# A change to a kernel

A Trainium2 kernel in raw Bass. Each change is traced through the code before it is run; then its result is given, and at the end why.

## The inputs

From the reference program:

~~~python
kernel_name = 'mk_vit_tower_cls_d2_tok_img1024_r4_85040b'
~~~

The reference program's inputs, by name, type and shape:

~~~text
x: float32 [32, 3, 96, 96]
cls_tok: float32 [1, 1, 256]
L0_tok_cls_token: float32 [1, 1, 256]
L0_tok_cls_pos_embedding: float32 [1, 1, 256]
L0_tok_ln1_g: float32 [768]
L0_tok_ln1_b: float32 [768]
L0_tok_W: float32 [768, 256]
L0_tok_bias: float32 [256]
L0_tok_ln2_g: float32 [256]
L0_tok_ln2_b: float32 [256]
L0_attn_w_attn: float32 [768, 256]
L0_attn_w_proj: float32 [256, 256]
L0_ffn_weight: float32 [256, 256]
L0_ffn_aux_weight1: float32 [256, 256]
L0_ffn_aux_weight2: float32 [256, 256]
L0_ffn_bias: float32 [256]
L1_attn_Wq: float32 [256, 256]
L1_attn_bq: float32 [256]
L1_attn_Wk: float32 [256, 256]
L1_attn_bk: float32 [256]
L1_attn_Wv: float32 [256, 256]
L1_attn_bv: float32 [256]
L1_attn_Wo: float32 [256, 256]
L1_attn_bo: float32 [256]
L1_attn_head_mask: float32 [16]
L1_ffn_Wg: float32 [256, 16]
L1_ffn_bg: float32 [16]
L1_ffn_W1: float32 [16, 256, 1024]
L1_ffn_b1: float32 [16, 1024]
L1_ffn_W2: float32 [16, 1024, 256]
L1_ffn_b2: float32 [16, 256]
~~~

## The kernel

This version passes the check below. Parts that the changes do not touch are left out, as marked.

~~~python
from contextlib import ExitStack
import numpy as np
import concourse.bass as bass
from concourse import mybir
F32 = mybir.dt.float32
BF16 = mybir.dt.bfloat16
U32 = mybir.dt.uint32
ALU = mybir.AluOpType
ACT = mybir.ActivationFunctionType
AX = mybir.AxisListType
NIMG, CH, IMG, PATCH, DIM = 32, 3, 96, 16, 256
HP = IMG // PATCH
SEQ = HP * HP + 2
NTOK = NIMG * SEQ
HEADS, HD = 16, 16
KC = DIM // 128
PC = CH * PATCH * PATCH // 128
TILE_IMGS = 3
TROWS = TILE_IMGS * SEQ
TILES = -(-NIMG // TILE_IMGS)
GROUP_IMGS = 6
GCOLS = GROUP_IMGS * SEQ
GROUPS = -(-NIMG // GROUP_IMGS)
PAIRS = NIMG // 2
PCOLS = 2 * SEQ
BROW = 64
PROWS = BROW + SEQ
HSTART = [0, 3, 6, 9, 12, 13]
VW = HD + 1
EXP, HID = 16, 1024
ROW = 2 * DIM + 2
HC = HID // 128
CAP = -(-NTOK // EXP)
ECOLS = 96
XNB = 3
XG = 3
SLOTS = 4
EPS = 1e-5
MAGIC = 12582912.0
NEG = -1.0e30
DROP = 65536.0
WEIGHTS = ["L0_ffn_weight", "L0_ffn_aux_weight1", "L1_attn_Wq", "L1_attn_Wk", "L1_attn_Wv", "L1_attn_Wo"]
INS = ["x", "cls_tok", "L0_tok_cls_token", "L0_tok_cls_pos_embedding", "L0_tok_ln1_g", "L0_tok_ln1_b",
# ... lines 44 to 47 left out
def constants():
# ... lines 49 to 67 left out
    pos = np.tile(one, (TILE_IMGS, 1)).astype(np.float32)
# ... lines 69 to 72 left out
def rows(t):
    return min(TROWS, NTOK - t * TROWS)
def cols(t):
    return slice(t * TROWS, t * TROWS + rows(t))
def gcols(g):
    return slice(g * GCOLS, min((g + 1) * GCOLS, NTOK))
def bc(ap, axis, n):
    v = ap.unsqueeze(axis)
    shape = list(v.shape)
    shape[axis] = n
    return v.to_broadcast(shape)
VB_ON = ("pool", "act")
PAIR, TILE = 10.0, 15.0
AFTER = {"tok": -70, "tokn": 8, "lns0": 9, "lnx0": 14, "lnt0": 20, "qk0": 0.5, "qk1": 0.2, "km": -9, "s": 0, "pt": 12, "vb": 8, "pv": 21, "ot": 33, "v": -8,
         "proj": 33.5, "lns": 0.1, "lnx": 4, "lnt": 9, "ffn": 13, "ffnr": 20, "log": 13, "cnt": 18, "scat": 24, "layer": 160}
VB_ON = ("act", "act")
LATER = {"dve": {}, "act": {}, "pool": {}, "pe": {}, "sp": {}}
def order(engine):
# ... lines 91 to 97 left out
    for l in range(2):
# ... lines 99 to 101 left out
        for t in range(TILES):
            b = z + PAIR * last(t) + A["proj"]
            at += [(z + PAIR * (TILE_IMGS * t // 2) + A["v"], "v", l, t), (b, "proj", l, t)]
            for after, norm in ((0, 1), (A["ffnr"], 2)) if l == 0 else ((0, 3),):
                at += [(b + after + A["lns"], "lns", norm, t), (b + after + A["lnx"], "lnx", norm, t), (b + after + A["lnt"], "lnt", norm, t)]
            at += [(b + A[kind], kind, 0, t) for kind in (("ffn", "ffnr") if l == 0 else ("log", "cnt", "scat"))]
        if l == 0:
            for g in range(GROUPS):
                at.append((PAIR * last(min(2 * g + 1, TILES - 1)) + A["proj"] + A["ffnr"] + A["lnt"] + A["qk1"], "qk", 1, g))
    at.sort(key=lambda a: a[0] + LATER[engine].get(a[1], 0))
    return [a[1:] for a in at]
def tower(nc, i, k, out):
# ... lines 114 to 116 left out
    for task in tasks:
        if task[0] in ("tok", "lnt", "ot", "proj", "ffn", "log", "cnt", "v"):
            uses[task] = n
            n += 1
# ... lines 121 to 130 left out
    for engine in LATER:
# ... lines 132 to 137 left out
    xbuf = nc.dram_tensor("expert_in", [NTOK, ROW], F32, kind="Internal").ap()
    with ExitStack() as ctx:
        def sb(name, shape, dt=F32):
            return ctx.enter_context(nc.sbuf_tensor(name, shape, dt))
        def sem(name):
            return ctx.enter_context(nc.semaphore(name))
        def carve(arena, sizes):
            at, found = 0, []
            for s in sizes:
                found.append(arena[:, at:at + s])
                at += s
            return found
        XW = CH * PATCH * IMG
        early = sb("early", [128, 2 * XW + PC * NTOK + PC * DIM + 3 * KC * DIM])
        x0, xn0, xT_, tws_, temp_ = carve(early, [XW, XW, PC * NTOK, PC * DIM, 3 * KC * DIM])
        a1T, wT, fB = [v.rearrange("p (k n) -> p k n", k=KC) for v in carve(temp_, [KC * DIM] * 3)]
        xT = xT_.rearrange("p (k n) -> p k n", k=PC)
        tokWg = tws_.rearrange("p (f c n) -> p f c n", f=2, c=CH)
# ... lines 156 to 162 left out
        P = P_.rearrange("p (b h n) -> p b h n", b=2, h=HEADS)
# ... lines 164 to 168 left out
        proj_nat = nat_[:, 3 * KC * DIM:4 * KC * DIM].rearrange("p (o n) -> p o n", o=KC)
        nat = {w: nat_[:, (4 + j) * KC * DIM:(5 + j) * KC * DIM].rearrange("p (o n) -> p o n", o=KC) for j, w in enumerate(WEIGHTS)}
        a2 = nat_[:, 10 * KC * DIM:11 * KC * DIM].rearrange("p (o n) -> p o n", o=KC)
        tokW = mid[:, 11 * KC * DIM:11 * KC * DIM + PC * DIM].rearrange("p (f c n) -> p f c n", f=2, c=CH)
# ... lines 173 to 186 left out
        xe = xe_.rearrange("p (e n) -> p e n", e=EXP)
        xeT = xeT_.rearrange("p (e k n) -> p e k n", e=EXP, k=KC)
        hT = hT_.rearrange("p (b c n) -> p b c n", b=2, c=HC)
        ysb = ysb_.rearrange("p (b n) -> p b n", b=2)
        b2B = b2B_.rearrange("p (b n) -> p b n", b=2)
        tokens = sb("tokens", [TROWS, TILES, ROW])
        h, xnd = tokens[:, :, 0:DIM], tokens[:, :, DIM:2 * DIM]
        ids = sb("ids", [TROWS, TILES])
        xnT = sb("xnT", [128, KC, NTOK])
        vt = sb("vt", [TROWS, 2, DIM])
        v3 = sb("v3", [TROWS, 2 * TILE_IMGS, DIM])
        xn = sb("xn", [TROWS, XNB, DIM])
        fv = sb("fv", [TROWS, 2, DIM])
        qkvT = sb("qkvT", [128, KC, 3 * DIM])
        projT = sb("projT", [128, KC, DIM])
        ffnW = sb("ffnW", [128, KC, DIM])
        wqkvT = sb("wqkvT", [128, KC, 3 * DIM])
        woT = sb("woT", [128, KC, DIM])
        gateW = sb("gateW", [128, KC, EXP])
        b1T = sb("b1T", [128, EXP * HC])
        ident = sb("ident", [128, 128])
        ones = sb("ones", [128, 128])
        headm = sb("headm", [128, 8])
        blockm = sb("blockm", [TROWS, HEADS])
        causb = sb("causb", [128, 8 * SEQ], BF16)
        identb = sb("identb", [128, PROWS], BF16)
        upto = sb("upto", [TROWS, TROWS])
        iota = sb("iota", [TROWS, EXP])
        addA = sb("addA", [TROWS, DIM])
        kinds = sb("kinds", [TROWS, 3])
        g2B = sb("g2B", [TROWS, DIM])
        biasB = sb("biasB", [TROWS, DIM])
        fbB = sb("fbB", [TROWS, DIM])
        boB = sb("boB", [TROWS, DIM])
        bv = sb("bv", [128, KC])
        hmB = sb("hmB", [128, HEADS])
        hm = sb("hm", [128, KC])
        hmh = sb("hmh", [128, KC, HEADS // KC])
        bgB = sb("bgB", [TROWS, EXP])
        bq = sb("bq", [128, KC])
        bk = sb("bk", [128, KC])
        g1 = sb("g1", [128, 2, CH])
        be1 = sb("be1", [128, 2, CH])
        mhalf = sb("mhalf", [128, 1])
        asum = sb("asum", [128, 2])
        qs = sb("qs", [128, 8])
        st = sb("st", [TROWS, 2, 6])
        mv = sb("mv", [TROWS, 5 * TILES, 2])
        rs = sb("rs", [TROWS, 5 * TILES, 1])
        mx = sb("mx", [PROWS, 2, HEADS])
        rec = sb("rec", [PROWS, 2, HEADS])
        lg = sb("lg", [TROWS, 2, EXP])
        top = sb("top", [TROWS, 2, 8])
        ti = sb("ti", [TROWS, 2, 8], U32)
        nmx = sb("nmx", [TROWS, 2])
        ex = sb("ex", [TROWS, EXP])
        se = sb("se", [TROWS, TILES])
        idf = sb("idf", [TROWS, TILES])
        oh = sb("oh", [TROWS, TILES, EXP])
        ohs = sb("ohs", [TROWS, 2, EXP])
        ohc = sb("ohc", [TROWS, EXP])
        pos = sb("pos", [TROWS, 2])
        drop = sb("drop", [TROWS, 1])
        slotf = sb("slotf", [TROWS, 1])
        sloti = sb("sloti", [TROWS, TILES], U32)
        idx = sb("idx", [CAP, 2], U32)
        bank = [ctx.enter_context(nc.psum_tensor(f"bank{b}", [128, 1024], F32)) for b in range(4)]
        Sp = bank[0][:, :].rearrange("p (f n) -> p f n", f=2)
        PTp = bank[1][:, :].rearrange("p (f n) -> p f n", f=2)
        Op = bank[2][:, 512:1024]
        G = [bank[3][:, 0:512], bank[3][:, 512:1024], bank[2][:, 0:512]]
        ring = [bank[b][:, 512 * f:512 * f + 512] for b in range(3) for f in range(2)]
        Hp = [bank[0][:, :].rearrange("p (f n) -> p f n", f=2), bank[1][:, :].rearrange("p (f n) -> p f n", f=2)]
        Yp = [G[2], Op]
        l_ident, l_tab, l_x, l_nat, l_tok, l_bias, l_zero = (
            sem("l_ident"), sem("l_tab"), [[sem(f"l_x{u}{c}") for c in range(CH)] for u in range(2)],
            [sem(f"l_nat{j}") for j in range(4)], sem("l_tok"), sem("l_bias"), sem("l_zero"))
        zeroed, consts, causal_ready, xstats, xrstd, xnorm_dve, xnorm_act = (
            sem("zeroed"), sem("consts"), sem("causal_ready"), sem("xstats"), sem("xrstd"), sem("xnorm_dve"), sem("xnorm_act"))
        ring_full = [sem(f"ring_full{b}") for b in range(6)]
        ring_free = [sem(f"ring_free{b}") for b in range(6)]
        asum_ready, quant_ready, tokw_ready, bias_ready, tables_ready, start_done = (
            sem("asum_ready"), sem("quant_ready"), sem("tokw_ready"), sem("bias_ready"), sem("tables_ready"), sem("start_done"))
        g_full, g_free = [sem(f"g_full{b}") for b in range(3)], [sem(f"g_free{b}") for b in range(3)]
        mv_ready, rs_ready, xn_ready = sem("mv_ready"), sem("rs_ready"), sem("xn_ready")
        km_ready, vb_ready = sem("km_ready"), sem("vb_ready")
        v_spread = [sem("v_spread0"), sem("v_spread1")]
        s_full, p_ready, p_exp, pt_full, pt_ready = sem("s_full"), sem("p_ready"), sem("p_exp"), sem("pt_full"), sem("pt_ready")
        o_full, on_ready = sem("o_full"), sem("on_ready")
        bo_added, tanh_ready, neg_ready, oh_ready, se_ready = (
            sem("bo_added"), sem("tanh_ready"), sem("neg_ready"), sem("oh_ready"), sem("se_ready"))
        slots_ready, pos_ready, scattered, pad_zero, ohs_ready = sem("slots_ready"), sem("pos_ready"), sem("scattered"), sem("pad_zero"), sem("ohs_ready")
        xe_loaded, rest_loaded = [sem(f"xe_loaded{j}") for j in range(-(-EXP // XG))], sem("rest_loaded")
        xe_full, xe_free = [sem("xe_full0"), sem("xe_full1")], [sem("xe_free0"), sem("xe_free1")]
        w1_here, w2_here = [sem(f"w1_here{s}") for s in range(SLOTS)], [sem(f"w2_here{s}") for s in range(SLOTS)]
        w1_used = [sem(f"w1_used{s}") for s in range(SLOTS)]
        hid_full, hid_act, hid_dve = [[sem(f"{n}{b}") for b in range(2)] for n in ("hid_full", "hid_act", "hid_dve")]
        y_full, y_taken, r_ready, r_stored, b2_here = [[sem(f"{n}{b}") for b in range(2)] for n in ("y_full", "y_taken", "r_ready", "r_stored", "b2_here")]
        stored = sem("stored")
        dve_done, act_done, pool_done = sem("dve_done"), sem("act_done"), sem("pool_done")
        def chain(eng, s):
            count = [0]
            def link(ins):
                count[0] += 1
                ins.then_inc(s, 1)
                eng.wait_ge(s, count[0])
            return link
        def x_uses(half):
            return [("x", half, kc, w3) for w3 in range(2) for kc in range(PC)]
        start = ([("T", "qkv0"), ("T", "qkv1"), ("T", "qkv2"), ("T", "proj"), ("sum",)] + x_uses(0)
                 + [("T", WEIGHTS[1]), ("T", WEIGHTS[0]), ("T", WEIGHTS[2]), ("bias",)] + x_uses(1)
                 + [("T", WEIGHTS[3]), ("T", WEIGHTS[4]), ("T", WEIGHTS[5]), ("b1",), ("fB",), ("bo",), ("fW",)])
        x_first = [("x", half, 0, 0) for half in range(2)]
        start_at = {u: n for n, u in enumerate(start)}
        on_dve = {("T", "qkv1"), ("T", "proj"), ("sum",), ("T", WEIGHTS[2]), ("bias",), ("T", WEIGHTS[3]), ("T", WEIGHTS[5]), ("fB",), ("bo",)}
        ring_total = [len([1 for n in range(len(start)) if n % 6 == b]) for b in range(6)]
        T_dst = {"qkv0": qkvT[:, :, 0:DIM], "qkv1": qkvT[:, :, DIM:2 * DIM], "qkv2": qkvT[:, :, 2 * DIM:], "proj": projT[:, :, :],
                 WEIGHTS[1]: a1T, WEIGHTS[0]: wT, WEIGHTS[2]: wqkvT[:, :, 0:DIM], WEIGHTS[3]: wqkvT[:, :, DIM:2 * DIM],
                 WEIGHTS[4]: wqkvT[:, :, 2 * DIM:], WEIGHTS[5]: woT[:, :, :]}
        T_src = {"qkv0": attn_nat[:, 0:2, :], "qkv1": attn_nat[:, 2:4, :], "qkv2": attn_nat[:, 4:6, :], "proj": proj_nat, **nat}
        T_load = {"qkv0": 0, "qkv1": 0, "qkv2": 0, "proj": 0, WEIGHTS[0]: 1, WEIGHTS[1]: 1, WEIGHTS[2]: 2, WEIGHTS[3]: 2, WEIGHTS[4]: 3, WEIGHTS[5]: 3}
        T_count = [4 * 16, 3 * 16, 2 * 16, 2 * 16]
        xs = [x0, x1]
        xv = [v[0:96, :].rearrange("p (r w q) -> p r w q", r=CH * PATCH, w=HP) for v in xs]
        xnv = [v[0:96, :].rearrange("p (w n) -> p w n", w=HP) for v in (xn0, x0)]
        def empty_ring(eng, op, link, u):
            n = start_at[u]
            b = n % 6
            eng.wait_ge(ring_full[b], n // 6 + 1)
            if u[0] == "T":
                d = T_dst[u[1]]
                scale = 0.25 if u[1] == WEIGHTS[2] else 1.0
                ins = op(d, ring[b].rearrange("p (k n) -> p k n", k=KC), scale)
            elif u[0] == "b1":
                ins = op(b1T[:, :], ring[b][:, 0:128], 1.0)
            elif u[0] in ("fB", "fW"):
                ins = op(fB if u[0] == "fB" else ffnW[:, :, :], ring[b].rearrange("p (k n) -> p k n", k=KC), 1.0)
            elif u[0] == "x":
                _, half, kc, w3 = u
                d = xT[:, kc, half * 16 * SEQ:(half + 1) * 16 * SEQ].rearrange("p (b s) -> p b s", s=SEQ)[:, :, 2:SEQ]
                d = d.rearrange("p b (y w) -> p b y w", w=HP)[:, :, :, 3 * w3:3 * w3 + 3]
                ins = op(d, ring[b][:, 0:288].rearrange("p (w b y) -> p b y w", w=3, y=HP), 1.0)
            ins.then_inc(ring_free[b], 1)
        def v_spread_count(u):
            return sum(16 * 3 * (rows(v % TILES) // SEQ) for v in range(u % 2, u + 1, 2))
        def values_in(eng, l, n):
            m = l * PAIRS + n + 1
            t = l * TILES + (2 * n + 1) // TILE_IMGS
            for u in (t - 1, t):
                if u >= 0:
                    eng.wait_ge(v_spread[u % 2], v_spread_count(u))
            if m > 3:
                eng.wait_ge(o_full, m - 3)
            return m
        def g_use(n):
            return n % 3, n // 3
        def emptied(eng, n):
            b, g = g_use(n)
            eng.wait_ge(g_free[b], g + 1)
        out_rows = out.rearrange("b s n -> (b s) n")
        block = ctx.enter_context(nc.Block())
        @block.sync
        def _(sp):
            sp.dma_start(ident[:, :], k["k_ident"]).then_inc(l_ident, 16)
            def images(u):
                for c in range(CH):
                    sp.dma_start(xs[u][0:96, c * PATCH * IMG:(c + 1) * PATCH * IMG],
                                 i["x"][16 * u:16 * u + 16, c].rearrange("b (y r) w -> b y (r w)", y=HP)).then_inc(l_x[u][c], 16)
            images(0)
            sp.dma_start(attn_nat, i["L0_attn_w_attn"].rearrange("(o p) n -> p o n", p=128)).then_inc(l_nat[0], 16)
            sp.dma_start(proj_nat, i["L0_attn_w_proj"].rearrange("(o p) n -> p o n", p=128)).then_inc(l_nat[0], 16)
            sp.dma_start(b1n, i["L1_ffn_b1"].rearrange("e (c p) -> (e c) p", p=128)).then_inc(l_nat[0], 16)
            sp.dma_start(causf, k["k_causal"]).then_inc(l_nat[0], 16)
            images(1)
            for j, names in ((1, ["L0_ffn_weight", "L0_ffn_aux_weight1", "L0_ffn_aux_weight2"]), (2, WEIGHTS[2:4]), (3, WEIGHTS[4:6])):
                for w in names:
                    sp.dma_start(a2 if w == "L0_ffn_aux_weight2" else nat[w], i[w].rearrange("(o p) n -> p o n", p=128)).then_inc(l_nat[j], 16)
            sp.wait_ge(zeroed, 1)
            sp.dma_start(xbuf[0:10 * TROWS, :].rearrange("(t p) n -> p t n", p=TROWS), bc(empty[:, :], 1, 10)).then_inc(l_zero, 16)
            sp.dma_start(xbuf[10 * TROWS:NTOK, :], empty[0:rows(10), :]).then_inc(l_zero, 16)
            pieces = 0
            for kind, l, n in order("sp"):
                if kind == "tok" and n == TILES - 1:
                    emptied(sp, uses[(kind, l, n)])
                    sp.wait_ge(start_done, 2)
                elif kind == "v":
                    m = l * TILES + n + 1
                    emptied(sp, uses[(kind, l, n)])
                    pairs = l * PAIRS + ((TILE_IMGS * (n - 1) - 1) // 2 + 1 if n >= 2 else 0)
                    if pairs:
                        sp.wait_ge(vb_ready, pairs)
                    for a in range(rows(n) // SEQ):
                        for j in range(3):
                            sp.dma_start(v3[j * SEQ:(j + 1) * SEQ, (TILE_IMGS * n + a) % (2 * TILE_IMGS), :], vt[a * SEQ:(a + 1) * SEQ, (m - 1) % 2, :]).then_inc(v_spread[(m - 1) % 2], 16)
                    if l == 1 and pieces < 2 * SLOTS:
                        s = pieces // 2
                        if pieces % 2 == 0:
                            sp.dma_start(w1s[s], i["L1_ffn_W1"][s].rearrange("(k p) n -> p k n", p=128)).then_inc(w1_here[s], 16)
                        else:
                            sp.dma_start(w2s[s], i["L1_ffn_W2"][s].rearrange("(c p) n -> p c n", p=128)).then_inc(w2_here[s], 16)
                        pieces += 1
            for t in range(TILES):
                emptied(sp, uses[("proj", 1, t)])
                sp.dma_start(out_rows[cols(t), :], h[0:rows(t), t, :]).then_inc(stored, 16)
            sp.wait_ge(scattered, 16 * TILES)
            for j in range(-(-EXP // XG)):
                e0, e1 = XG * j, min(XG * j + XG, EXP)
                sp.dma_start(xe[0:CAP, e0:e1, DIM:2 * DIM], xbuf[e0 * CAP:e1 * CAP, DIM:2 * DIM].rearrange("(e p) n -> p e n", p=CAP)).then_inc(xe_loaded[j], 16)
            with nc.allow_non_contiguous_dma(reason="two words of each token's row"):
                for part in (slice(0, DIM), slice(2 * DIM, ROW)):
                    sp.dma_start(xe[0:CAP, :, part], xbuf[:, part].rearrange("(e p) n -> p e n", p=CAP)).then_inc(rest_loaded, 16)
            with sp.Fori(1, EXP // SLOTS) as it:
                for s in range(SLOTS):
                    sp.wait_ge(w1_used[s], it)
                    sp.dma_start(w1s[s], i["L1_ffn_W1"][bass.ds(it * SLOTS + s, 1)].rearrange("e (k p) n -> p (e k) n", p=128)).then_inc(w1_here[s], 16)
                    sp.wait_ge(y_full[s % 2], it * (SLOTS // 2) + s // 2 - 1)
                    sp.dma_start(w2s[s], i["L1_ffn_W2"][bass.ds(it * SLOTS + s, 1)].rearrange("e (c p) n -> p (e c) n", p=128)).then_inc(w2_here[s], 16)
        @block.gpsimd
        def _(pool):
            link = chain(pool, pool_done)
            eng = nc.gpsimd
            eng.memset(mhalf[:, :], -0.5)
            eng.memset(ones[:, :], 1.0).then_inc(consts, 1)
            pool.dma_start(tokW.rearrange("p f c n -> p f (c n)"), i["L0_tok_W"].rearrange("(f p c) n -> p f (c n)", f=2, c=CH)).then_inc(l_tok, 16)
            with nc.allow_non_contiguous_dma(reason="small vectors laid over partitions"):
# ... lines 412 to 419 left out
            def patch_scales(u):
                pool.wait_ge(xstats, u + 1)
                link(eng.tensor_scalar(xrs[:, u, :], xmv[:, u, :, 1], EPS, None, ALU.add))
                link(eng.tensor_tensor(xrs[:, u, :], xrs[:, u, :], mhalf[0:96, :].to_broadcast([96, HP]), ALU.pow))
                link(eng.tensor_tensor(xnb[:, u, :], xrs[:, u, :], xmv[:, u, :, 0], ALU.mult))
                eng.tensor_scalar(xnb[:, u, :], xnb[:, u, :], -1.0, None, ALU.mult).then_inc(xrstd, 1)
            patch_scales(0)
            patch_scales(1)
            pool.wait_ge(l_bias, 16 * 21)
            link(eng.tensor_tensor(clsB[:, 1, :], clsB[:, 1, :], clsB[:, 2, :], ALU.add))
            for v, c in ((l2bB, 0), (clsB[:, 0, :], 1), (clsB[:, 1, :], 2)):
# ... lines 431 to 490 left out
            def results(b):
                eng.indirect_dma_start(out=out_rows, out_offset=bass.IndirectOffsetOnAxis(ap=idx[:, b:b + 1], axis=0), in_=ysb[0:CAP, b, :],
                                       in_offset=None, bounds_check=NTOK - 1, oob_is_err=False).then_inc(r_stored[b], 16)
# ... lines 494 to 505 left out
        def _(pe):
            mm, tr = nc.tensor.matmul, nc.tensor.transpose
            pe.wait_ge(l_ident, 16)
            for u in start:
# ... lines 510 to 513 left out
                if u[0] == "T":
                    pe.wait_ge(l_nat[T_load[u[1]]], T_count[T_load[u[1]]])
                    for kc in range(KC):
                        for oc in range(KC):
                            ins = tr(ring[b][:, kc * DIM + oc * 128:kc * DIM + oc * 128 + 128], T_src[u[1]][:, oc, kc * 128:kc * 128 + 128], ident[:, :])
                elif u[0] == "b1":
                    ins = tr(ring[b][:, 0:128], b1n, ident[:, :])
                elif u[0] == "sum":
                    pe.wait_ge(asum_ready, 1)
                    pe.wait_ge(consts, 1)
                    ins = mm(ring[b][:, 0:2], ones[:, :], asum[:, :], start=True, stop=True)
                elif u[0] == "fB":
                    pe.wait_ge(ring_free[start_at[("T", WEIGHTS[1])] % 6], start_at[("T", WEIGHTS[1])] // 6 + 1)
                    for ic in range(KC):
                        for kc in range(KC):
                            ins = mm(ring[b][:, ic * DIM:(ic + 1) * DIM], a1T[:, kc, ic * 128:ic * 128 + 128], a2[:, kc, :], start=kc == 0, stop=kc == KC - 1)
                elif u[0] == "fW":
                    for d in (("fB",), ("T", WEIGHTS[0])):
                        pe.wait_ge(ring_free[start_at[d] % 6], start_at[d] // 6 + 1)
                    for ic in range(KC):
                        for kc in range(KC):
                            ins = mm(ring[b][:, ic * DIM:(ic + 1) * DIM], wT[:, kc, ic * 128:ic * 128 + 128], fB[:, kc, :], start=kc == 0, stop=kc == KC - 1)
                elif u[0] == "bias":
                    pe.wait_ge(l_tok, 48)
                    for j in range(PC):
                        f, c = j % 2, j // 2
                        ins = mm(ring[b][0:TROWS, 0:DIM], be1[:, f, c:c + 1].to_broadcast([128, TROWS]), tokW[:, f, c, :], start=j == 0, stop=j == PC - 1)
                elif u[0] == "bo":
                    pe.wait_ge(ring_free[start_at[("T", WEIGHTS[5])] % 6], start_at[("T", WEIGHTS[5])] // 6 + 1)
                    for kc in range(KC):
                        ins = mm(ring[b][0:TROWS, 0:DIM], bv[:, kc:kc + 1].to_broadcast([128, TROWS]), woT[:, kc, :], start=kc == 0, stop=kc == KC - 1)
# ... lines 545 to 554 left out
            def take(n):
                b, m = g_use(n)
                if m:
                    pe.wait_ge(g_free[b], m)
                elif b == 2:
                    pe.wait_ge(ring_free[4], ring_total[4])
                return G[b], g_full[b]
            done = {"v": 0, "s": 0, "pt": 0, "pv": 0, "ot": 0, "lnt": 0}
            for kind, l, n in order("pe"):
                done[kind] = done.get(kind, 0) + 1
                m = done[kind]
                if kind == "tok":
                    if n == 0:
                        pe.wait_ge(tokw_ready, 1)
                        for b in range(6):
                            at = [start_at[u] for u in x_uses(1) if start_at[u] % 6 == b][-1]
                            pe.wait_ge(ring_free[b], at // 6 + 1)
                    ps, full = take(uses[(kind, l, n)])
# ... lines 573 to 646 left out
                elif kind == "ot":
# ... lines 648 to 651 left out
                    ins.then_inc(full, 1)
                elif kind == "proj":
                    for p in range(TILE_IMGS * n // 2, min((TILE_IMGS * n + 2) // 2, PAIRS - 1) + 1):
                        emptied(pe, uses[("ot", l, p)])
# ... lines 656 to 676 left out
            def transpose(j):
                pe.wait_ge(xe_loaded[j], 16)
                if j >= 2:
                    pe.wait_ge(xe_free[j % 2], j // 2)
                for e in range(XG * j, min(XG * j + XG, EXP)):
                    for kc in range(KC):
                        at = ((e - XG * j) * KC + kc) * CAP
                        ins = tr(G[j % 2][:, at:at + CAP], xe[0:CAP, e, DIM + kc * 128:DIM + kc * 128 + 128], ident[0:CAP, 0:CAP])
                ins.then_inc(xe_full[j % 2], 1)
            def transposed(j):
                pe.wait_ge(xe_free[j % 2], j // 2 + 1)
# ... lines 688 to 729 left out
        def _(act):
            link = chain(act, act_done)
            eng = nc.scalar
            for d, v in ((biasB[:, :], i["L0_tok_bias"]), (g2B[:, :], i["L0_tok_ln2_g"]), (l2bB, i["L0_tok_ln2_b"]),
# ... lines 734 to 737 left out
                         (bgB[:, :], i["L1_ffn_bg"])):
                act.dma_start(d, v.partition_broadcast(d.shape[0])).then_inc(l_bias, 16)
            for d, v in ((kinds, "k_kinds"), (addA, "k_pos"), (headm, "k_head"), (blockm, "k_block"), (upto, "k_upto"), (iota, "k_iota"), (ids, "k_ids")):
                act.dma_start(d[:, :], k[v]).then_inc(l_bias, 16)
            with nc.allow_non_contiguous_dma(reason="small vectors laid over partitions"):
                for d, v in ((bq, "L1_attn_bq"), (bk, "L1_attn_bk"), (bv, "L1_attn_bv")):
                    act.dma_start(d[:, :], i[v].rearrange("(k p) -> p k", p=128)).then_inc(l_bias, 16)
            act.dma_start(gateW[:, :, :], i["L1_ffn_Wg"].rearrange("(k p) n -> p k n", p=128)).then_inc(l_bias, 16)
            def copy(d, s, scale):
                return eng.activation(d, s, ACT.Copy, scale=scale)
            for u in start:
                if u == x_first[0]:
                    act.wait_ge(xrstd, 1)
                    for w in range(1, HP, 2):
                        eng.activation(xnv[0][:, w, :].rearrange("p (r q) -> p r q", q=PATCH), xv[0][:, :, w, :], ACT.Identity,
                                       bias=xnb[:, 0, w:w + 1], scale=xrs[:, 0, w:w + 1]).then_inc(xnorm_act, 1)
                if u not in on_dve:
                    empty_ring(act, copy, link, u)
            act.wait_ge(ring_free[0], 1)
# ... lines 757 to 759 left out
            for kind, l, n in order("act"):
# ... lines 761 to 767 left out
                elif kind == "qk":
                    width = gcols(n).stop - gcols(n).start
                    for j, d in ((0, qT), (1, kT)):
# ... lines 771 to 774 left out
                        else:
                            for oc in range(KC):
                                ins = eng.activation(d[:, oc, gcols(n)], G[b][:, oc * width:(oc + 1) * width], ACT.Identity, bias=(bk if j else bq)[:, oc:oc + 1])
                        ins.then_inc(g_free[b], 1)
                elif kind == "v":
# ... lines 780 to 797 left out
                    if m > 2:
                        act.wait_ge(o_full, m - 2)
                    eng.copy(PTs[0:TROWS, n % 2].rearrange("p (f j) n -> p f (j n)", f=2), PTp[0:TROWS, :, 0:3 * PROWS]).then_inc(pt_ready, 1)
                elif kind == "ot":
                    act.wait_ge(g_full[b], g + 1)
                    s = G[b][:, 0:2 * PROWS].rearrange("p (f n) -> p f n", f=2)
                    for a, r0 in ((0, 0), (1, BROW)):
                        ins = eng.copy(OT[:, :, n * PCOLS + a * SEQ:n * PCOLS + (a + 1) * SEQ], s[:, :, r0:r0 + SEQ])
                    ins.then_inc(g_free[b], 1)
                elif kind == "ffn":
                    emptied(act, uses[(kind, l, n)])
                    eng.activation(fv[0:rows(n), n % 2, :], fv[0:rows(n), n % 2, :], ACT.Tanh).then_inc(tanh_ready, 1)
                elif kind == "log":
                    act.wait_ge(neg_ready, n + 1)
                    eng.activation(ex[0:rows(n), :], lg[0:rows(n), n % 2, :], ACT.Exp, bias=nmx[0:rows(n), n % 2:n % 2 + 1],
                                   accum_out=se[0:rows(n), n:n + 1]).then_inc(se_ready, 1)
            def empty_group(j):
                act.wait_ge(xe_full[j % 2], j // 2 + 1)
                ne = min(XG, EXP - XG * j)
                eng.copy(xeT[:, XG * j:XG * j + ne, :, 0:CAP], G[j % 2][:, 0:ne * KC * CAP].rearrange("p (e k n) -> p e k n", k=KC, n=CAP)).then_inc(xe_free[j % 2], 1)
            empty_group(0)
            def hidden(it, first=False):
                for b in range(2):
                    act.wait_ge(hid_full[b], it * 2 + 1)
                    if not first:
                        act.wait_ge(y_full[b], it)
                    for c in range(HC // 2):
                        ins = eng.activation(hT[:, b, c, :], Hp[b][:, 0, c * ECOLS:c * ECOLS + CAP], ACT.Relu, bias=b1T[:, bass.ds((it * 2 + b) * HC + c, 1)])
                    ins.then_inc(hid_act[b], 1)
                    if first:
                        empty_group(2 * b + 2)
            hidden(0, first=True)
            with act.Fori(1, EXP // 2) as it:
                hidden(it)
        @block.vector
        def _(dve):
            link = chain(dve, dve_done)
            eng = nc.vector
            def copy(d, s, scale):
                return eng.tensor_copy(d, s) if scale == 1.0 else eng.tensor_scalar(d, s, scale, None, ALU.mult)
            def patch_stats(u):
                for w in range(HP):
                    for f in range(2):
                        dve.wait_ge(l_x[u][1], 16)
                        if w == 0:
                            dve.wait_ge(l_x[u][0], 16)
                            dve.wait_ge(l_x[u][2], 16)
                        ins = eng.bn_stats(xst[:, u, w, f, :], xv[u][:, 24 * f:24 * f + 24, w, :])
                link(ins)
                for w in range(HP):
                    ins = eng.bn_aggr(xmv[:, u, w, :], xst[:, u, w].rearrange("p f s -> p (f s)"))
                ins.then_inc(xstats, 1)
            def quantise():
                for name in ("qkv0", "qkv1", "qkv2", "proj"):
                    n = start_at[("T", name)]
                    dve.wait_ge(ring_free[n % 6], n // 6 + 1)
                for w, inv in ((qkvT[:, :, :], 2), (projT[:, :, :], 3)):
                    ins = eng.tensor_scalar(w, w, qs[:, inv:inv + 1], MAGIC, ALU.mult, ALU.add)
                link(ins)
                for w in (qkvT[:, :, :], projT[:, :, :]):
                    ins = eng.tensor_scalar(w, w, MAGIC, -2.0, ALU.subtract, ALU.max)
                link(ins)
                for w, c in ((qkvT[:, :, 0:DIM], 4), (qkvT[:, :, DIM:], 0), (projT[:, :, :], 1)):
                    ins = eng.tensor_scalar(w, w, 2.0, qs[:, c:c + 1], ALU.min, ALU.mult)
                ins.then_inc(quant_ready, 1)
            patch_stats(0)
            dve.wait_ge(l_nat[0], 64)
            eng.tensor_copy(causb[:, :], causf)
            dve.wait_ge(l_ident, 16)
            eng.tensor_copy(identb[:, :], ident[:, 0:PROWS]).then_inc(causal_ready, 1)
            eng.tensor_reduce(asum[:, 0:1], attn_nat, AX.XY, ALU.add, apply_absolute_value=True)
            eng.tensor_reduce(asum[:, 1:2], proj_nat, AX.XY, ALU.add, apply_absolute_value=True).then_inc(asum_ready, 1)
            for u in start:
                if u in x_first:
                    half = u[1]
                    dve.wait_ge(xrstd, half + 1)
                    if half:
                        dve.wait_ge(xnorm_dve, HP // 2)
                        dve.wait_ge(xnorm_act, HP // 2)
                    for w in range(0, HP, 1 if half else 2):
                        eng.tensor_scalar(xnv[half][:, w, :].rearrange("p (r q) -> p r q", q=PATCH), xv[half][:, :, w, :], xmv[:, half, w, 0:1],
                                          xrs[:, half, w:w + 1], ALU.subtract, ALU.mult).then_inc(xnorm_dve, 1)
                    if half == 0:
                        patch_stats(1)
                    else:
                        quantise()
                if u[0] == "sum":
                    n = start_at[u]
                    b = n % 6
                    dve.wait_ge(ring_full[b], n // 6 + 1)
                    for c, size in ((0, 3 * DIM * DIM), (1, DIM * DIM)):
                        ins = eng.tensor_scalar(qs[:, c:c + 1], ring[b][:, c:c + 1], 1.0 / size, 1e-8, ALU.mult, ALU.max)
                    link(ins)
                    eng.tensor_scalar(qs[:, 4:5], qs[:, 0:1], 0.25, None, ALU.mult)
                    link(eng.reciprocal(qs[:, 2:4], qs[:, 0:2]))
                    eng.tensor_copy(qs[:, 6:8], ring[b][:, 0:2]).then_inc(ring_free[b], 1)
                elif u[0] == "bias":
                    n = start_at[u]
                    b = n % 6
                    dve.wait_ge(ring_full[b], n // 6 + 1)
                    dve.wait_ge(l_bias, 16 * 21)
                    eng.tensor_tensor(biasB[:, :], ring[b][0:TROWS, 0:DIM], biasB[:, :], ALU.add).then_inc(ring_free[b], 1)
                elif u[0] == "bo":
                    n = start_at[u]
                    b = n % 6
                    dve.wait_ge(ring_full[b], n // 6 + 1)
                    eng.tensor_tensor(boB[:, :], ring[b][0:TROWS, 0:DIM], boB[:, :], ALU.add).then_inc(ring_free[b], 1)
                elif u == ("T", WEIGHTS[5]):
                    n = start_at[u]
                    b = n % 6
                    link(eng.tensor_tensor(hmh[:, :, :], bc(headm[:, :], 1, KC), hmB[:, :].rearrange("p (k a) -> p k a", k=KC), ALU.mult))
                    link(eng.tensor_reduce(hm[:, :], hmh[:, :, :], AX.X, ALU.add))
                    dve.wait_ge(ring_full[b], n // 6 + 1)
                    for kc in range(KC):
                        ins = eng.tensor_scalar(woT[:, kc, :], ring[b][:, kc * DIM:(kc + 1) * DIM], hm[:, kc:kc + 1], None, ALU.mult)
                    ins.then_inc(ring_free[b], 1)
                elif u in on_dve:
                    empty_ring(dve, copy, link, u)
            link(eng.memset(nmx[:, 0:1], 0.0))
            eng.tensor_copy(nmx[0:1, 0:1], nmx[0:1, 0:1]).then_inc(start_done, 1)
            dve.wait_ge(tables_ready, 1)
            dve.wait_ge(l_zero, 32)
            normed = [0]
            def stats(src, r, j):
                q = normed[0] % 2
                normed[0] += 1
                if normed[0] > 2:
                    dve.wait_ge(mv_ready, normed[0] - 2)
                link(eng.bn_stats(st[0:r, q, :], src))
                eng.bn_aggr(mv[0:r, j, :], st[0:r, q, :]).then_inc(mv_ready, 1)
            done = {}
            for kind, l, n in order("dve"):
                done[kind] = done.get(kind, 0) + 1
                m = done[kind]
                r = rows(n)
                if (kind, l, n) in uses:
                    b, g = g_use(uses[(kind, l, n)])
                if kind == "tok":
                    dve.wait_ge(g_full[b], g + 1)
                    eng.tensor_tensor(h[0:r, n, :], G[b][0:r, 0:DIM], biasB[0:r, :], ALU.add).then_inc(g_free[b], 1)
                    dve.wait_ge(g_free[b], g + 1)
                    stats(h[0:r, n, :], r, n)
                elif kind == "tokn":
                    dve.wait_ge(rs_ready, rs_rank[("tok", 0, n)])
                    link(eng.scalar_tensor_tensor(out=h[0:r, n, :], in0=h[0:r, n, :], scalar=mv[0:r, n, 0:1], in1=g2B[0:r, :], op0=ALU.subtract, op1=ALU.mult))
                    link(eng.scalar_tensor_tensor(out=h[0:r, n, :], in0=h[0:r, n, :], scalar=rs[0:r, n, :], in1=addA[0:r, :], op0=ALU.mult, op1=ALU.add))
                elif kind == "lns":
                    stats(h[0:r, n, :], r, (l + 1) * TILES + n)
                elif kind == "lnx":
                    dve.wait_ge(rs_ready, rs_rank[("lns", l, n)])
                    if m > XNB:
                        emptied(dve, uses[lnt_tasks[m - 1 - XNB]])
                    j = (l + 1) * TILES + n
                    d = xnd[0:r, n, :] if l == 3 else xn[0:r, (m - 1) % XNB, :]
                    eng.tensor_scalar(d, h[0:r, n, :], mv[0:r, j, 0:1], rs[0:r, j, :], ALU.subtract, ALU.mult).then_inc(xn_ready, 1)
                elif kind == "s":
                    dve.wait_ge(s_full, m)
                    sv = Sp[0:PROWS, :, 0:8 * SEQ].rearrange("p f (h n) -> p f h n", h=8)
                    mxv = mx[:, n % 2, :].rearrange("p (f h) -> p f h", f=2)
                    link(eng.tensor_reduce(mxv, sv, AX.X, ALU.max))
                    if m > 2:
                        dve.wait_ge(pt_full, m - 2)
                    eng.tensor_tensor(P[0:PROWS, n % 2].rearrange("p (f h) n -> p f h n", f=2), sv, bc(mxv, 3, SEQ), ALU.subtract).then_inc(p_ready, 1)
                elif kind == "pv":
                    dve.wait_ge(o_full, m)
                    if m > 2:
                        emptied(dve, uses[("ot",) + divmod(m - 3, PAIRS)])
                    ov = Op[0:PROWS, 0:HEADS * VW].rearrange("p (h d) -> p h d", h=HEADS)
                    link(eng.reciprocal(rec[:, n % 2, :], ov[:, :, HD]))
                    eng.tensor_tensor(On[0:PROWS, n % 2, :].rearrange("p (h d) -> p h d", h=HEADS), ov[:, :, 0:HD], bc(rec[:, n % 2, :], 2, HD),
                                      ALU.mult).then_inc(on_ready, 1)
                elif kind == "proj":
                    dve.wait_ge(g_full[b], g + 1)
                    if l == 1:
                        dve.wait_ge(bo_added, n + 1)
                    eng.tensor_tensor(h[0:r, n, :], h[0:r, n, :], G[b][0:r, 0:DIM], ALU.add).then_inc(g_free[b], 1)
                    dve.wait_ge(g_free[b], g + 1)
                elif kind == "ffn":
                    dve.wait_ge(g_full[b], g + 1)
                    eng.tensor_tensor(fv[0:r, n % 2, :], G[b][0:r, 0:DIM], fbB[0:r, :], ALU.add).then_inc(g_free[b], 1)
                elif kind == "ffnr":
                    dve.wait_ge(tanh_ready, n + 1)
                    link(eng.tensor_tensor(h[0:r, n, :], h[0:r, n, :], fv[0:r, n % 2, :], ALU.add))
                elif kind == "log":
                    q = n % 2
                    dve.wait_ge(g_full[b], g + 1)
                    if n >= 2:
                        dve.wait_ge(se_ready, n - 1)
                    eng.tensor_tensor(lg[0:r, q, :], G[b][0:r, 0:EXP], bgB[0:r, :], ALU.add).then_inc(g_free[b], 1)
                    dve.wait_ge(g_free[b], g + 1)
                    link(eng.max(top[0:r, q, :], lg[0:r, q, :]))
                    eng.tensor_scalar(nmx[0:r, q:q + 1], top[0:r, q, 0:1], -1.0, None, ALU.mult).then_inc(neg_ready, 1)
                    link(eng.max_index(ti[0:r, q, :], top[0:r, q, :], lg[0:r, q, :]))
                    link(eng.tensor_copy(idf[0:r, n:n + 1], ti[0:r, q, 0:1]))
                    eng.tensor_scalar(oh[0:r, n, :], iota[0:r, :], idf[0:r, n:n + 1], None, ALU.is_equal).then_inc(oh_ready, 1)
                elif kind == "cnt":
                    dve.wait_ge(g_full[b], g + 1)
                    dve.wait_ge(oh_ready, n + 1)
                    if n:
                        dve.wait_ge(pos_ready, n)
                    if n >= 2:
                        dve.wait_ge(slots_ready, n - 1)
                    eng.tensor_tensor(ohc[0:r, :], oh[0:r, n, :], G[b][0:r, 0:EXP], ALU.mult).then_inc(g_free[b], 1)
                    dve.wait_ge(g_free[b], g + 1)
                    eng.tensor_reduce(pos[0:r, n % 2:n % 2 + 1], ohc[0:r, :], AX.X, ALU.add)
                    dve.wait_ge(se_ready, n + 1)
                    eng.reciprocal(tokens[0:r, n, 2 * DIM + 1:ROW], se[0:r, n:n + 1]).then_inc(pos_ready, 1)
            def empty_group(j):
                dve.wait_ge(xe_full[j % 2], j // 2 + 1)
                ne = min(XG, EXP - XG * j)
                eng.tensor_copy(xeT[:, XG * j:XG * j + ne, :, 0:CAP], G[j % 2][:, 0:ne * KC * CAP].rearrange("p (e k n) -> p e k n", k=KC, n=CAP)).then_inc(xe_free[j % 2], 1)
            empty_group(1)
            def hidden(it, first=False):
                for b in range(2):
                    dve.wait_ge(hid_full[b], it * 2 + 2)
                    if not first:
                        dve.wait_ge(y_full[b], it)
                    for c in range(HC // 2, HC):
                        ins = eng.tensor_scalar(hT[:, b, c, :], Hp[b][:, 1, (c - 4) * ECOLS:(c - 4) * ECOLS + CAP], b1T[:, bass.ds((it * 2 + b) * HC + c, 1)], 0.0,
                                                ALU.add, ALU.max)
                    ins.then_inc(hid_dve[b], 1)
# ... lines 1019 to 1035 left out
def kernel(**inputs):
# ... lines 1037 to 1041 left out
    for name in INS:
        arrays[f"in_{name}"] = a = _np.ascontiguousarray(inputs[name])
        args[name] = nc.dram_tensor(f"in_{name}", a.shape, mybir.dt.from_np(a.dtype), kind="ExternalInput").ap()
    for name, a in constants().items():
        arrays[name] = a
        tables[name] = nc.dram_tensor(name, a.shape, mybir.dt.from_np(a.dtype), kind="ExternalInput").ap()
    out = nc.dram_tensor("out", (NIMG, SEQ, DIM), F32, kind="ExternalOutput").ap()
# ... lines 1049 to 1052 left out
~~~

## The check

Each version is built for the chip and then run in the instruction-level simulator with its race detector on. The run must end, and the outputs must be finite and agree with the reference within bounds. A version can fail by a data race, a semaphore race, a deadlock, NaN or inf, wrong values, a read of memory that it has not written, or a refusal by the build. The simulator fills memory that was never written with NaN and refuses most reads of bytes that still belong to an earlier tile.

## Change 1, to the kernel above

~~~diff
--- before.py
+++ after.py
@@ -294,11 +294,11 @@
         def x_uses(half):
             return [("x", half, kc, w3) for w3 in range(2) for kc in range(PC)]
         start = ([("T", "qkv0"), ("T", "qkv1"), ("T", "qkv2"), ("T", "proj"), ("sum",)] + x_uses(0)
-                 + [("T", WEIGHTS[1]), ("T", WEIGHTS[0]), ("T", WEIGHTS[2]), ("bias",)] + x_uses(1)
-                 + [("T", WEIGHTS[3]), ("T", WEIGHTS[4]), ("T", WEIGHTS[5]), ("b1",), ("fB",), ("bo",), ("fW",)])
+                 + [("T", WEIGHTS[1]), ("T", WEIGHTS[0]), ("T", WEIGHTS[2]), ("T", WEIGHTS[3]), ("T", WEIGHTS[4])] + x_uses(1)
+                 + [("T", WEIGHTS[5]), ("bias",), ("b1",), ("fB",), ("bo",), ("fW",)])
         x_first = [("x", half, 0, 0) for half in range(2)]
         start_at = {u: n for n, u in enumerate(start)}
-        on_dve = {("T", "qkv1"), ("T", "proj"), ("sum",), ("T", WEIGHTS[2]), ("bias",), ("T", WEIGHTS[3]), ("T", WEIGHTS[5]), ("fB",), ("bo",)}
+        on_dve = {("T", "qkv1"), ("T", "proj"), ("sum",), ("T", WEIGHTS[2]), ("bias",), ("T", WEIGHTS[5]), ("fB",), ("bo",)}
         ring_total = [len([1 for n in range(len(start)) if n % 6 == b]) for b in range(6)]
         T_dst = {"qkv0": qkvT[:, :, 0:DIM], "qkv1": qkvT[:, :, DIM:2 * DIM], "qkv2": qkvT[:, :, 2 * DIM:], "proj": projT[:, :, :],
                  WEIGHTS[1]: a1T, WEIGHTS[0]: wT, WEIGHTS[2]: wqkvT[:, :, 0:DIM], WEIGHTS[3]: wqkvT[:, :, DIM:2 * DIM],
~~~

### Trace

1. The diff.
- Hunk 1, `start`: the transposes of `WEIGHTS[3]` and `WEIGHTS[4]` move before `x_uses(1)`, and `("bias",)` moves after `("T", WEIGHTS[5])`. This touches ring slots `n % 6`, `ring_full`/`ring_free` counts, `start_at`, `l_nat[2]`, `l_nat[3]`, `biasB` and `wqkvT`.
- Hunk 1, `on_dve`: `("T", WEIGHTS[3])` is removed, so ACT empties it into `wqkvT[:, :, DIM:2 * DIM]`.

2. Positions, with PC = 6 and 12 entries per `x_uses`.
- Old: 0-3 T, 4 sum, 5-16 x0, 17 W1, 18 W0, 19 W2, 20 bias, 21-32 x1, 33 W3, 34 W4, 35 W5, 36 b1, 37 fB, 38 bo, 39 fW.
- New: 17 W1, 18 W0, 19 W2, 20 W3, 21 W4, 22-33 x1, 34 W5, 35 bias, 36-39 as before.
- The length is still 40, so `ring_total` is [7,7,7,7,6,6]. The wait `pe.wait_ge(ring_free[4], ring_total[4])` now ends on W5 at 34 (slot 4, sixth use), before PE writes G[2] = ring[4].

3. Is every entry emptied exactly once? ACT takes `u not in on_dve`: W3 (n=20, slot 2, waits `ring_full[2] >= 4`) and W4 (n=21, slot 3, >= 4). DVE no longer matches W3. An activation Copy with scale 1.0 from PSUM to fp32 SBUF is legal. One increment per entry remains.

4. Loads. W3 waits `l_nat[2] >= 32` and W4 waits `l_nat[3] >= 32`, each the full count of two DMAs. SP issues them before `sp.wait_ge(zeroed, 1)` with no earlier wait, so the earlier PE wait is always met. W4 reads `nat[...]` only after its load completes.

5. A wait cycle? DVE at `x_first[1]` (n=22) waits on `xrstd >= 2`, `xnorm_dve` and `xnorm_act`, none of which depends on entries 17-21. `quantise()` waits on slots of n=0..3 at count 1, all long emptied. DVE's W2 (n=19) still precedes it. PE reaches bias at 35 after reuse of slot 5 from n=29 (ACT). DVE handles 34, 35, 37 and 38 in order. No cycle forms among printed lines; PE's common ring wait (lines 510-513) is left out.

6. Readers of `wqkvT`. The layer-1 matmuls come after PE's `fW` and `tok` waits. The old W4 write was already an ACT write at n=34; W3 at n=20 lies in slot 2. PE's tok loop waits on the last x1 entry per slot: n=30,31,32,33,28,29. For slot 2 that is n=32, `ring_free[2] >= 6`, which counts W3's increment (fourth). For slot 3, n=33, `>= 6` counts W4. Both writes are complete before any `tok` matmul.

7. Do the last-x1 waits stay unambiguous? A slot is refilled only after being freed, so its increments come in use order even across ACT and DVE. Slot 4: n=28 needs 5, slot 5: n=29 needs 5. `bo` waits `ring_free[4] >= 6` for W5, which is DVE's write of `woT`. `fB` and `fW` read W1 (17), W0 (18) and fB (37), all unmoved.

8. `biasB`. DVE writes it with `eng.tensor_tensor(biasB[:, :], ring[b][0:TROWS, 0:DIM], biasB[:, :], ALU.add).then_inc(ring_free[b], 1)`, now on slot 5. DVE reads it in `tok`. Between the two sits `link(eng.memset(nmx[:, 0:1], 0.0))` plus later DVE instructions. Lines 431-490 of the gpsimd block are left out.

9. `l_bias` on DVE. The only printed DVE wait `dve.wait_ge(l_bias, 16 * 21)` sits in the `bias` branch. Previously bias (20) came before W5 (35); now W5 (34) comes first. The W5 branch reads `headm` and `hmB`:
`link(eng.tensor_tensor(hmh[:, :, :], bc(headm[:, :], 1, KC), hmB[:, :]...`
`headm` is loaded by `act.dma_start(d[:, :], k[v]).then_inc(l_bias, 16)`. Both links run before `dve.wait_ge(ring_full[b], ...)`.

10. Does another chain order that read after the DMA's completion? DVE's earlier waits, besides its own `link` waits on `dve_done`, are `l_x`, `l_nat[0]`, `l_ident`, `xrstd`, `xnorm_*`, `ring_full` and `ring_free`.
- `xrstd` is raised by pool in `patch_scales`, before `pool.wait_ge(l_bias, 16 * 21)`.
- ACT issues the DMAs but shows no wait on `l_bias` in its start loop. The Trainium skill, "DMA: Bandwidth & Descriptors", says only the full completion semaphore shows that data has landed.
- PE's entries up to n=19 wait on `l_ident`, `l_nat`, `asum_ready`, `consts` and x normalisation, not on `l_bias`.

No printed line orders the `headm` DMA write before DVE's read. The data has probably landed by then in simulated time, yet the two accesses are unordered on every schedule.

11. Remaining place: `bo` at 38 reads `boB` after the bias wait at 35, so it stays covered. No space changes.

12. Weighing. Ring counts, loads and wait cycles close. The one open fault is DVE's read of `headm` (and `hmB`) in the W5 branch, which lost the `l_bias` wait that the bias entry supplied. It is structural and comes at n=34. The forecast is a data race between the ACT-queue DMA write and the VectorE read; an unwritten-memory read is less likely, since the loads are issued long before.

Verdict before the run: it fails with a data race (chance of passing: 6 in 100).

### Result

The version failed with a data race.

~~~text
RaceCondition: Single-core race (core 0)
READ(headm) without proper synchronization with prior op WRITE(headm) that updates l_bias to 208, but this READ only waited on l_bias >= 0. The prior op is SDMA packets on HWDGE queue of Activation (qActDynamicHW) engines 0,1,2,3,4,5,6,7,8,9,10,11,12,13,14,15 (#12 on engine 0).
Prior Instruction I-3515 : ACT DMACopy out=[dt.float32@headm_set:[[8, 128], [1, 8]]] in=[dt.float32@k_head_set:[[8, 128], [1, 8]]] queue=qActDynamicHW mode=Copy oob_is_err=True cce_op=AluOpType.bypass single_packet=False ant_dge_precooked=True  update:S[l_bias]+=16
Current Instruction I-4533 : DVE TensorTensor out=[dt.float32@hmh_set:[[16, 128], [1, 16]]] in=[dt.float32@headm_set:[[8, 128], [0, 2], [1, 8]], dt.float32@hmB_set:[[16, 128], [1, 16]]] op=AluOpType.mult  update:S[dve_done]++1
~~~

## Trying a fix

Step 9 found this fault. `READ(headm)` by DVE is the `hmh` multiply at n=34, and `WRITE(headm)` raises `l_bias` to 208. The read waited for 0, since `bias` moved to n=35. The wait for `16 * 21` = 336 must precede both links; there it also reaches PE's `bv` read in `bo`, through W5's `ring_free`.

~~~diff
--- before.py
+++ after.py
@@ -906,4 +906,5 @@
                     n = start_at[u]
                     b = n % 6
+                    dve.wait_ge(l_bias, 16 * 21)
                     link(eng.tensor_tensor(hmh[:, :, :], bc(headm[:, :], 1, KC), hmB[:, :].rearrange("p (k a) -> p k a", k=KC), ALU.mult))
                     link(eng.tensor_reduce(hm[:, :], hmh[:, :, :], AX.X, ALU.add))
~~~

DVE now waits for `l_bias` at 336 before it reads `headm`. The printed ACT loads run without a wait and the old bias branch reached the same count, so no deadlock is added. No count or space changes. The remaining risk is a left-out reader of `biasB` or `wqkvT`, or a left-out wait that relied on the old places in the ring. The later bias wait is only redundant, so passing is likely. Chance of passing: 85 in 100.

The patched version passed the check.

The run confirms that the fault is gone with the new order of `start` kept; the patched version was not run on a chip. The patch cures it: the read needs the full count, and the wait merely moves one entry ahead of the bias branch, whose own wait is now redundant on that queue. No part of the change is given up. No race on PE's `bv` read was reported before, so its cover rests on the printed order.

## Why change 1 failed

The rule comes from the Trainium skill, "DMA: Bandwidth & Descriptors": a DMA's data is known to have landed only once its full increment has arrived, and with several DMAs in flight on one semaphore a partial count can be filled by later ones. Before the change the bias branch at n=20 supplied the full wait ahead of these lines, on the same queue.

The ordering is missing on a chip too. Stale `headm` would corrupt `hm` and `woT`, but the load is issued long before n=34, and whether it is ever late there was not run.

The trace in hindsight. Steps 9 and 10 decided it: step 9 saw that the `l_bias` wait now follows the `headm` read, and step 10 found no indirect chain in the printed lines.

Step 12 is false in calling the `headm` and `hmB` read the one open fault, and step 11 checked only VectorE's read of `boB`. PE's `bo` matmul at n=38 reads `bv`, which is also loaded on `l_bias`. Its printed wait is `ring_free[4] >= 6`, raised by the `WEIGHTS[5]` branch, which after the move no longer follows the `l_bias` wait, so no printed line orders that read either. The message does not report it; the added wait precedes that increment and so covers it.

Step 5 left PE's common ring wait open, step 6 rested on left-out layer-1 matmuls, and step 8 left lines 431-490 of the gpsimd block open. The patched version keeps the new order and passes, which settles these for the simulator. Step 12 named `hmB` as a second unordered read without its load being printed; the message names only `headm`, and the added wait likely covers `hmB` too.

To carry over. When entries of a schedule list are reordered, list for each engine the semaphore waits inside a moved branch, and check which other accesses relied on that wait and now run before it, both on that engine and on engines ordered only through its later increments.
